# A change to a kernel

A Trainium2 kernel in raw Bass. Each change is traced through the code before it is run; then its result is given, and at the end why.

## The inputs

From the reference program:

~~~python
kernel_name = 'mk_perceiver_d1_seqx_r4_1b7396'
~~~

The reference program's inputs, by name, type and shape:

~~~text
x: float32 [4, 256, 256]
ctx_1024: float32 [4, 4096, 256]
mask_BxS2_bk0: bool [4, 4096]
L0_xattn_g1: float32 [256]
L0_xattn_b1: float32 [256]
L0_xattn_g2: float32 [256]
L0_xattn_b2: float32 [256]
L0_xattn_Wq: float32 [256, 1024]
L0_xattn_Wkv: float32 [256, 2048]
L0_xattn_Wout: float32 [1024, 256]
L0_attn_Qw: float32 [256, 256]
L0_attn_Kw: float32 [256, 256]
L0_attn_Vw: float32 [256, 256]
L0_ffn_wqkv: float32 [2, 256, 1536]
L0_ffn_q_scale: float32 [2, 64]
L0_ffn_k_scale: float32 [2, 64]
L0_ffn_wo: float32 [2, 512, 256]
L0_ffn_ln_g: float32 [2, 256]
L0_ffn_ln_b: float32 [2, 256]
L0_ffn_w1: float32 [2, 256, 1364]
L0_ffn_b1: float32 [2, 1364]
L0_ffn_w2: float32 [2, 682, 256]
L0_ffn_b2: float32 [2, 256]
~~~

## The kernel

This version passes the check below. Parts that the changes do not touch are left out, as marked.

~~~python
from contextlib import ExitStack
import numpy as np
import concourse.bass as bass
from concourse import mybir
F32 = mybir.dt.float32
F32R = mybir.dt.float32r
I32 = mybir.dt.int32
U8 = mybir.dt.uint8
ALU = mybir.AluOpType
ACT = mybir.ActivationFunctionType
X_AXIS = mybir.AxisListType.X
P = 128
BIG = 3.0e38
FAR = 1.0e25
EPS = 1e-5
B, L, D = 4, 256, 256
CTX = 4096
H, DH = 16, 64
CH = 256
NCH = CTX // CH
KC = D // P
QT = L // P
KT = CH // P
NG = H // 2
GU = 2 * QT
TILES = B * QT
ITEMS = 1 + NCH
PLAN = 2 * ITEMS + 2
LH, LDH, LI = 8, 64, 512
HID = 682
HB = 6
DEPTH = 2
# ... lines 33 to 37 left out
def spread(ap, shape):
    return ap.partition_broadcast(shape)
def prepare_stage(nc, t, sems, args):
# ... lines 41 to 44 left out
    with nc.Block() as block:
        @block.sync
        def _(sp):
            sp.dma_start(t.ident[:], args["ident"]).then_inc(s["ident_loaded"], 16)
            sp.dma_start(t.mask_rows[:], args["mask_BxS2_bk0"]).then_inc(s["mask_loaded"], 16)
            sp.dma_start(t.iota[:], args["iota"]).then_inc(s["iota_loaded"], 16)
            sp.dma_start(t.first_key[:], args["first_key"]).then_inc(s["iota_loaded"], 16)
            sp.dma_start(t.next_slot[:], args["next_slot"]).then_inc(s["iota_loaded"], 16)
            sp.dma_start(t.x[:], args["x"].rearrange("b (t p) d -> p (b t) d", p=P)).then_inc(s["x_loaded"], 16)
            sp.dma_start(t.wkv_raw[:], args["L0_xattn_Wkv"].rearrange("(k p) n -> p k n", p=P)).then_inc(s["wkv_loaded"], 16)
            sp.dma_start(t.wq_raw[:], args["L0_xattn_Wq"].rearrange("(k p) n -> p k n", p=P)).then_inc(s["wq_loaded"], 16)
            sp.dma_start(t.wout_raw[:], args["L0_xattn_Wout"].rearrange("(k p) n -> p k n", p=P)).then_inc(s["wout_loaded"], 16)
            for col, name in enumerate(("g1", "b1", "g2", "b2")):
                with nc.allow_non_contiguous_dma("a vector of the width onto the partitions"):
                    sp.dma_start(t.norm[:, col // 2, (col % 2) * KC:(col % 2 + 1) * KC], args[f"L0_xattn_{name}"].rearrange("(k p) -> p k", p=P)
                                 ).then_inc(s["params_loaded"], 16)
            sp.wait_ge(s["plan_rows"], 1)
            sp.dma_start(t.plan_flat[0:1, :].rearrange("p (b c) -> p b c", b=B), t.plan_rows[:]).then_inc(s["plan_moved"], 16)
            sp.wait_ge(s["params_loaded"], 64)
            sp.wait_ge(s["plan_moved"], 16)
        @block.scalar
        def _(act):
            act.wait_ge(s["x_var"], 1)
            act.activation(t.x_std[:], t.x_mv[:, :, 1], ACT.Sqrt, bias=t.eps[:]).then_inc(s["x_std"], 1)
            for loaded, raw, (hi, lo) in weights:
                act.wait_ge(s[loaded], 16)
                act.activation(hi[:], raw[:], ACT.Copy).then_inc(s["hi_done"], 1)
        @block.vector
        def _(dve):
            dve.memset(t.mask8[:], 1)
            dve.memset(t.eps[:], EPS)
            dve.wait_ge(s["mask_loaded"], 16)
            dve.wait_ge(s["iota_loaded"], 48)
            step = [0]
            def then(ins):
                step[0] += 1
                ins.then_inc(s["any_done"], 1)
                dve.wait_ge(s["any_done"], step[0])
            flags, upto, place = t.scratch[0:B, 0:NCH], t.scratch[0:B, 16:32], t.scratch[0:B, 32:48]
            then(dve.tensor_reduce(flags, t.mask_rows[:].rearrange("b (c k) -> b c k", k=CH), X_AXIS, ALU.max))
            then(dve.memset(t.ones[:], 1.0))
            then(dve.tensor_tensor_scan(upto, t.ones[0:B, :], flags, 0.0, ALU.mult, ALU.add))
            then(dve.tensor_scalar(place, flags, -1001.0, 1000.0, ALU.mult, ALU.add))
            then(dve.tensor_tensor(place, place, upto, ALU.add))
            hits = t.hits[0:B]
            then(dve.tensor_tensor(hits, place.unsqueeze(1).broadcast_to([B, NCH, NCH]),
                                   t.iota[:, 0:NCH].unsqueeze(2).broadcast_to([B, NCH, NCH]), ALU.is_equal))
            then(dve.tensor_tensor(hits, hits, t.first_key[:].unsqueeze(1).broadcast_to([B, NCH, NCH]), ALU.mult))
            then(dve.tensor_reduce(t.plan_rows[:, 0:NCH], hits, X_AXIS, ALU.add))
            dve.memset(t.plan_rows[:, NCH:ITEMS], 0.0)
            slots = t.plan_rows[:, ITEMS:2 * ITEMS]
            then(dve.tensor_scalar(slots, t.iota[:], upto[:, NCH - 1:NCH], None, ALU.is_equal))
            then(dve.tensor_scalar(slots, slots, t.next_slot[:], None, ALU.mult))
            then(dve.tensor_scalar(t.plan_rows[:, 2 * ITEMS:PLAN - 1], upto[:, NCH - 1:NCH], 1.0, None, ALU.add))
            dve.memset(t.plan_rows[:, PLAN - 1:PLAN], 0.0).then_inc(s["plan_rows"], 1)
            dve.wait_ge(s["x_loaded"], 16)
            for k in range(TILES):
                last = dve.bn_stats(t.x_stats[:, k, :], t.x[:, k, :])
            then(last)
            for k in range(TILES):
                last = dve.bn_aggr(t.x_mv[:, k, :], t.x_stats[:, k, :])
            last.then_inc(s["x_var"], 1)
            dve.wait_ge(s["x_std"], 1)
            then(dve.reciprocal(t.x_rstd[:], t.x_std[:]))
            for k in range(TILES):
                dve.tensor_scalar(t.raw[:, 1 + k // QT, k % QT, :], t.x[:, k, :], t.x_mv[:, k, 0:1], t.x_rstd[:, k:k + 1],
                                  ALU.subtract, ALU.mult)
            dve.wait_ge(s["plan_moved"], 16)
            flat = t.plan_flat[:].rearrange("p (b c) -> p b c", b=B)
            for b in range(1, B):
                then(dve.tensor_tensor(flat[:, b, PLAN - 1:PLAN], flat[:, b - 1, PLAN - 1:PLAN],
                                       flat[:, b - 1, PLAN - 2:PLAN - 1], ALU.add))
            dve.tensor_copy(t.plan[:], t.plan_flat[:]).then_inc(s["plan_done"], 1)
            for n, (_, raw, (hi, lo)) in enumerate(weights):
                dve.wait_ge(s["hi_done"], n + 1)
                dve.tensor_tensor(lo[:], raw[:], hi[:].bitcast(F32), ALU.subtract).then_inc(s["lo_done"], 1)
            dve.wait_ge(s["params_loaded"], 64)
            for slot in range(1 + B):
                last = dve.tensor_copy(t.gains[:, slot, :], t.norm[:, 0 if slot == 0 else 1, :])
            then(last)
            dve.wait_ge(s["lo_done"], 3)
def cross_stage(nc, t, sems, args):
    names = (
        "raw_loaded", "pen_loaded", "pen_used", "q_done", "q_hi", "q_ready", "state_zero",
        "stats_done", "var", "std", "rstd_done", "z_ready", "z_turned", "wide", "x_hi", "x_ready",
        "k_done", "k_hi", "k_ready", "v_done", "v_act", "v_dve",
        "s_done", "s_read", "bias_ready", "alpha_ready", "p_ready", "t_done", "pt_act", "pt_dve",
        "pv_done", "rescaled", "o_added", "dve_step", "pool_step",
        "o_norm", "o_turned", "ot_hi", "ot_lo", "out_done", "x_added")
    s = {n: sems(n) for n in names}
    tokens = args["ctx_1024"].rearrange("b n d -> (b n) d")
    mask_row = args["mask_BxS2_bk0"].rearrange("b (o n) -> o (b n)", o=1)
    wk = [w[:, :, 0:H * DH] for w in t.wkv]
    wv = [w[:, :, H * DH:2 * H * DH] for w in t.wkv]
    q_banks = [t.turn[0], t.turn[1], t.proj]
    k_banks = [t.proj[:], t.s_ps[0][:, 0:2, :].rearrange("p u n -> p (u n)"), t.turn[0][:], t.turn[1][:]]
    v_banks = [t.proj, t.turn[0], t.turn[1], t.proj]
    def counts(eng, b):
        n = eng.value_load(t.plan[0:1, bass.ds(b * PLAN + 2 * ITEMS, 1)], min_val=1, max_val=ITEMS)
        before = eng.value_load(t.plan[0:1, bass.ds(b * PLAN + 2 * ITEMS + 1, 1)], min_val=0, max_val=(B - 1) * ITEMS)
        return n, before
    def value_part(u):
        return t.v[:, u % 2, (u // 2) * 512:(u // 2 + 1) * 512]
    with nc.Block() as block:
        @block.sync
        def _(sp):
            with sp.Fori(0, B) as b:
                count, before = counts(sp, b)
                with sp.Fori(0, count) as i:
                    n = before + i
                    first_key = sp.value_load(t.plan[0:1, bass.ds(b * PLAN + i, 1)], min_val=0, max_val=B * CTX - CH)
                    sp.wait_ge(s["z_ready"], n + 1)
                    sp.dma_start(t.raw[:, 0, :, :], tokens[bass.ds(first_key, CH), :].rearrange("(t p) d -> p t d", p=P)).then_inc(s["raw_loaded"], 16)
                    sp.wait_ge(s["pen_used"], n + 1)
                    sp.dma_start(t.mask8[:, 0, :], mask_row[:, bass.ds(first_key, CH)].partition_broadcast(P)).then_inc(s["pen_loaded"], 16)
        @block.tensor
        def _(pe):
            def queries(b):
                pe.wait_ge(s["x_added"], 2 * b + 2)
                for u in range(4):
                    if u == 3:
                        pe.wait_ge(s["q_ready"], 4 * b + 1)
                    for m in range(2):
                        mt = 2 * u + m
                        for kc in range(KC):
                            last = split_product(pe, q_banks[u % 3][:, m * L:(m + 1) * L],
                                                 [w[:, kc, mt * P:(mt + 1) * P] for w in t.wq],
                                                 [x[:, kc, :] for x in t.xt], kc == 0, kc == KC - 1)
                    last.then_inc(s["q_done"], 1)
            def turn_tokens(m):
                pe.wait_ge(s["z_ready"], m + 1)
                for kc in range(KC):
                    for kt in range(KT):
                        last = pe.transpose(t.proj[:, (kc * KT + kt) * P:(kc * KT + kt + 1) * P],
                                            t.z[:, kt, kc * P:(kc + 1) * P], t.ident[:])
                last.then_inc(s["z_turned"], 1)
            def project_keys(m, u):
                if u == 0:
                    pe.wait_ge(s["x_ready"], m + 1)
                if u == 1:
                    pe.wait_ge(s["s_read"], 8 * m + 1)
                for half in range(2):
                    mt = 2 * u + half
                    for kc in range(KC):
                        last = split_product(pe, k_banks[u][:, half * CH:(half + 1) * CH],
                                             [w[:, kc, mt * P:(mt + 1) * P] for w in wk],
                                             [x[:, kc, :] for x in t.xt], kc == 0, kc == KC - 1)
                last.then_inc(s["k_done"], 1)
            def project_values(n, u):
                if u == 0:
                    pe.wait_ge(s["k_ready"], 4 * n + 1)
                if u == 1 or u == 2:
                    pe.wait_ge(s["k_ready"], 4 * n + u + 2)
                if u == 3:
                    pe.wait_ge(s["v_act"], 2 * n + 1)
                for kc in range(KC):
                    last = split_product(pe, v_banks[u][:], [x[:, kc, u % 2 * P:(u % 2 + 1) * P] for x in t.xt],
                                         [w[:, kc, (u // 2) * 512:(u // 2 + 1) * 512] for w in wv], kc == 0, kc == KC - 1)
                last.then_inc(s["v_done"], 1)
            def scores(b, n, g):
                if g == 0:
                    pe.wait_ge(s["k_ready"], 4 * n + 2)
                    pe.wait_ge(s["q_ready"], 4 * b + 4)
                if g == 4 or g == 6:
                    pe.wait_ge(s["k_ready"], 4 * n + g // 2 + 1)
                pe.wait_ge(s["s_read"], 8 * n + g + 1)
                for u in range(GU):
                    h, qt = 2 * g + u // QT, u % QT
                    pe.matmul(t.s_ps[g % 2][:, u, :], t.qh[:, h, qt * P:(qt + 1) * P], t.kp[:, h, :], start=True, stop=False)
                    last = pe.matmul(t.s_ps[g % 2][:, u, :], t.ql[:, h, qt * P:(qt + 1) * P], t.kp[:, h, :], start=False, stop=True)
                last.then_inc(s["s_done"], 1)
            def turn_probs(n, g):
                pe.wait_ge(s["p_ready"], 8 * n + g + 1)
                if g == 0:
                    pe.wait_ge(s["v_act"], 2 * n + 2)
                    pe.wait_ge(s["v_dve"], 2 * n + 1)
                else:
                    pe.wait_ge(s["pt_act"], 8 * n + g)
                    pe.wait_ge(s["pt_dve"], 8 * n + g)
                for u in range(GU):
                    for kt in range(KT):
                        last = pe.transpose(t.turn[u // 2][:, ((u % 2) * KT + kt) * P:((u % 2) * KT + kt + 1) * P],
                                            t.probs[g % 3][:, u, kt * P:(kt + 1) * P], t.ident[:])
                last.then_inc(s["t_done"], 1)
            def weighted_values(n, g):
                pe.wait_ge(s["pt_act"], 8 * n + g + 1)
                pe.wait_ge(s["pt_dve"], 8 * n + g + 1)
                pe.wait_ge(s["o_added"], 8 * n + g + NG)
                for u in range(GU):
                    h = 2 * g + u // QT
                    for kt in range(KT):
                        last = pe.matmul(t.pv_ps[:, u, :], t.pt[g % 3][:, u, kt, :], t.v[:, kt, h * DH:(h + 1) * DH],
                                         start=(kt == 0), stop=(kt == KT - 1))
                last.then_inc(s["pv_done"], 1)
            def output_projection(b):
                pe.wait_ge(s["o_norm"], b + 1)
                for u in range(4):
                    if u >= 2:
                        pe.wait_ge(s["ot_lo"], 4 * b + u - 1)
                    for k in range(2):
                        for qt in range(QT):
                            last = pe.transpose(t.turn[u % 2][:, k * L + qt * P:k * L + (qt + 1) * P],
                                                t.onorm[:, qt, (2 * u + k) * P:(2 * u + k + 1) * P], t.ident[:])
                    last.then_inc(s["o_turned"], 1)
                pe.wait_ge(s["ot_lo"], 4 * b + 4)
                for qt in range(QT):
                    for k in range(8):
                        last = split_product(pe, t.s_ps[qt][:, 0, :], [o[:, k, qt * P:(qt + 1) * P] for o in t.ot],
                                             [w[:, k, :] for w in t.wout], k == 0, k == 7)
                    last.then_inc(s["out_done"], 1)
            turn_tokens(0)
            for u in range(2):
                project_keys(0, u)
            with pe.Fori(0, B) as b:
                count, before = counts(pe, b)
                pe.wait_ge(s["k_ready"], 4 * before + 1)
                queries(b)
                with pe.Fori(0, count) as i:
                    n = pe.snap(before + i)
                    for j in range(NG + 4):
                        if j < NG:
                            scores(b, n, j)
                        if j == 1:
                            for u in (2, 3):
                                project_keys(n, u)
                        if j == 2:
                            for u in range(3):
                                project_values(n, u)
                        if j == 3:
                            project_values(n, 3)
                        if j == 5:
                            pe.wait_ge(s["v_dve"], 2 * n + 2)
                            turn_tokens(n + 1)
                        if j >= 4:
                            weighted_values(n, j - 4)
                        if 2 <= j < NG + 2:
                            turn_probs(n, j - 2)
                        if j == 8:
                            project_keys(n + 1, 0)
                        if j == 9:
                            project_keys(n + 1, 1)
                output_projection(b)
        @block.scalar
        def _(act):
            def deviations(m):
                act.wait_ge(s["var"], m + 1)
                act.activation(t.std[:], t.mv[:, :, 1], ACT.Sqrt, bias=t.eps[:]).then_inc(s["std"], 1)
            def tokens_hi(m):
                act.wait_ge(s["wide"], m + 1)
                act.activation(t.xt[0][:].rearrange("p k n -> p (k n)"), t.wide[:].rearrange("p k n -> p (k n)"), ACT.Copy
                               ).then_inc(s["x_hi"], 1)
            def keys_hi(m, u):
                act.wait_ge(s["k_done"], 4 * m + u + 1)
                pair = k_banks[u].rearrange("p (m n) -> p m n", m=2)
                heads = t.kp[0:DH, 4 * u:4 * u + 4, :].rearrange("p (m o) n -> p m o n", o=2)
                act.activation(heads[:, :, 0, :], pair[0:DH], ACT.Copy)
                act.activation(heads[:, :, 1, :], pair[DH:P], ACT.Copy).then_inc(s["k_hi"], 1)
            def softmax_part(n, g):
                act.wait_ge(s["bias_ready"], 8 * n + g + 1)
                act.wait_ge(s["rescaled"], 8 * n + g + 1)
                act.activation(t.alpha[:, GU * g:GU * (g + 1)], t.mdiff[:, GU * g:GU * (g + 1)], ACT.Exp,
                               scale=0.125).then_inc(s["alpha_ready"], 1)
                for u in range(GU):
                    at = GU * g + u
                    last = act.activation(t.probs[g % 3][:, u, :], t.s_sb[g % 2][:, u, :], ACT.Exp,
                                          bias=t.mbias[:, at:at + 1], scale=0.125, accum_out=t.rowsum[:, at:at + 1])
                last.then_inc(s["p_ready"], 1)
            def store_turned(n, g):
                act.wait_ge(s["t_done"], 8 * n + g + 1)
                if g >= 3:
                    act.wait_ge(s["pv_done"], 8 * n + g - 2)
                act.activation(t.pt[g % 3][:, 0:2, :, :].rearrange("p u k q -> p (u k q)"), t.turn[0][:], ACT.Copy
                               ).then_inc(s["pt_act"], 1)
            deviations(0)
            tokens_hi(0)
            for u in range(2):
                keys_hi(0, u)
            with act.Fori(0, B) as b:
                count, before = counts(act, b)
                for u in range(4):
                    act.wait_ge(s["q_done"], 4 * b + u + 1)
                    pair = q_banks[u % 3][:].rearrange("p (m n) -> p m n", m=2)
                    for o in range(2):
                        for half in (slice(0, DH), slice(DH, P)):
                            last = act.activation(t.qh[half, 4 * u + o:4 * u + 4:2, :], pair[o * DH:(o + 1) * DH], ACT.Copy)
                    last.then_inc(s["q_hi"], 1)
                with act.Fori(0, count) as i:
                    n = act.snap(before + i)
                    for g in range(NG + 2):
                        if g == 2:
                            act.wait_ge(s["v_done"], 4 * n + 3)
                            act.activation(value_part(2), v_banks[2][:], ACT.Copy).then_inc(s["v_act"], 1)
                        if g == 3:
                            deviations(n + 1)
                        if g == 7:
                            tokens_hi(n + 1)
                        if g < NG:
                            softmax_part(n, g)
                        if g == 0:
                            for u in (2, 3):
                                keys_hi(n, u)
                        if g == 1:
                            act.wait_ge(s["v_done"], 4 * n + 1)
                            act.activation(value_part(0), v_banks[0][:], ACT.Copy).then_inc(s["v_act"], 1)
                        if g >= 2:
                            store_turned(n, g - 2)
                        if g >= 8:
                            keys_hi(n + 1, g - 8)
                for u in range(4):
                    act.wait_ge(s["o_turned"], 4 * b + u + 1)
                    act.activation(t.ot[0][:, 2 * u:2 * u + 2, :].rearrange("p k n -> p (k n)"), t.turn[u % 2][:], ACT.Copy
                                   ).then_inc(s["ot_hi"], 1)
        @block.gpsimd
        def _(pool):
            with pool.Fori(0, B) as b:
                count, before = counts(pool, b)
                with pool.Fori(0, count) as i:
                    n = pool.snap(before + i)
                    for g in range(NG):
                        cols = slice(GU * g, GU * (g + 1))
                        if g == 0:
                            pool.wait_ge(s["state_zero"], b + 1)
                        pool.wait_ge(s["alpha_ready"], 8 * n + g + 1)
                        pool.wait_ge(s["o_added"], 8 * n + g + 1)
                        pool.tensor_tensor(t.o[:, cols, :], t.o[:, cols, :],
                                           t.alpha[:, cols].unsqueeze(2).broadcast_to([P, GU, DH]), ALU.mult)
                        pool.tensor_tensor(t.den[:, cols], t.den[:, cols], t.alpha[:, cols], ALU.mult).then_inc(s["pool_step"], 1)
                        pool.wait_ge(s["pool_step"], 8 * n + g + 1)
                        pool.wait_ge(s["p_ready"], 8 * n + g + 1)
                        pool.tensor_tensor(t.den[:, cols], t.den[:, cols], t.rowsum[:, cols], ALU.add).then_inc(s["rescaled"], 1)
        @block.vector
        def _(dve):
            dve.memset(t.tick[:], 0.0).then_inc(s["s_read"], 2)
            dve.memset(t.pen[:], 0.0).then_inc(s["o_added"], NG)
            dve.memset(t.mbias[:], 0.0).then_inc(s["rescaled"], NG)
            dve.memset(t.mdiff[:], 0.0).then_inc(s["pen_used"], 1)
            dve.memset(t.mnew[:], 0.0).then_inc(s["x_added"], 2)
            def slot_of(buffer, slot):
                return buffer[:, bass.ds(slot, 1)].rearrange("p o k n -> p (o k) n")
            def statistics(m, slot):
                for k in range(KT):
                    last = dve.bn_stats(t.stats[:, k, :], slot_of(t.raw, slot)[:, k, :])
                last.then_inc(s["stats_done"], 1)
            def variances(m):
                dve.wait_ge(s["stats_done"], m + 1)
                dve.memset(t.tick[:, 1:2], 0.0)
                for k in range(KT):
                    last = dve.bn_aggr(t.mv[:, k, :], t.stats[:, k, :])
                last.then_inc(s["var"], 1)
            def inverse_deviations(m):
                dve.wait_ge(s["std"], m + 1)
                dve.reciprocal(t.rstd[:], t.std[:]).then_inc(s["rstd_done"], 1)
            def normalised(m, slot):
                dve.wait_ge(s["rstd_done"], m + 1)
                for k in range(KT):
                    last = dve.tensor_scalar(t.z[:, k, :], slot_of(t.raw, slot)[:, k, :], t.mv[:, k, 0:1], t.rstd[:, k:k + 1],
                                             ALU.subtract, ALU.mult)
                last.then_inc(s["z_ready"], 1)
            def gained(m, slot):
                dve.wait_ge(s["z_turned"], m + 1)
                gain = t.gains[:, bass.ds(slot, 1), :].rearrange("p o n -> p (o n)")
                for kc in range(KC):
                    last = dve.tensor_scalar(t.wide[:, kc, :], t.proj[:, kc * CH:(kc + 1) * CH], gain[:, kc:kc + 1],
                                             gain[:, KC + kc:KC + kc + 1], ALU.mult, ALU.add)
                last.then_inc(s["wide"], 1)
            def tokens_lo(m):
                dve.wait_ge(s["x_hi"], m + 1)
                dve.tensor_tensor(t.xt[1][:], t.wide[:], t.xt[0][:].bitcast(F32), ALU.subtract).then_inc(s["x_ready"], 1)
            def keys_lo(m, u):
                dve.wait_ge(s["k_hi"], 4 * m + u + 1)
                pair = k_banks[u].rearrange("p (m n) -> p m n", m=2)
                hi = t.kp[0:DH, 4 * u:4 * u + 4, :].rearrange("p (m o) n -> p m o n", o=2).bitcast(F32)
                lo = t.kp[DH:P, 4 * u:4 * u + 4, :].rearrange("p (m o) n -> p m o n", o=2)
                dve.tensor_tensor(lo[:, :, 0, :], pair[0:DH], hi[:, :, 0, :], ALU.subtract)
                dve.tensor_tensor(lo[:, :, 1, :], pair[DH:P], hi[:, :, 1, :], ALU.subtract).then_inc(s["k_ready"], 1)
            statistics(0, 1)
            variances(0)
            inverse_deviations(0)
            normalised(0, 1)
            gained(0, 1)
            tokens_lo(0)
            for u in range(2):
                keys_lo(0, u)
            with dve.Fori(0, B) as b:
                count, before = counts(dve, b)
                dve.memset(t.mstate[:], -BIG)
                dve.memset(t.den[:], 0.0)
                dve.memset(t.o[:], 0.0).then_inc(s["state_zero"], 1)
                for u in range(4):
                    dve.wait_ge(s["q_hi"], 4 * b + u + 1)
                    pair = q_banks[u % 3][:].rearrange("p (m n) -> p m n", m=2)
                    for o in range(2):
                        for half in (slice(0, DH), slice(DH, P)):
                            last = dve.tensor_tensor(t.ql[half, 4 * u + o:4 * u + 4:2, :], pair[o * DH:(o + 1) * DH],
                                                     t.qh[half, 4 * u + o:4 * u + 4:2, :].bitcast(F32), ALU.subtract)
                    last.then_inc(s["q_ready"], 1)
                with dve.Fori(0, count) as i:
                    n = dve.snap(before + i)
                    slot = dve.value_load(t.plan[0:1, bass.ds(b * PLAN + ITEMS + i, 1)], min_val=0, max_val=B)
                    for g in range(NG + 5):
                        if g >= 5:
                            cols = slice(GU * (g - 5), GU * (g - 4))
                            dve.wait_ge(s["pv_done"], 8 * n + g - 4)
                            dve.wait_ge(s["rescaled"], 8 * n + g - 4 + NG)
                            dve.tensor_tensor(t.o[:, cols, :], t.o[:, cols, :], t.pv_ps[:], ALU.add).then_inc(s["o_added"], 1)
                        if g == 1:
                            dve.wait_ge(s["raw_loaded"], 16 * n + 16)
                            dve.memset(t.tick[:, 2:3], 0.0)
                            statistics(n + 1, slot)
                        if g == 4:
                            inverse_deviations(n + 1)
                        if g < NG:
                            cols = slice(GU * g, GU * (g + 1))
                            dve.wait_ge(s["s_done"], 8 * n + g + 1)
                            if g >= 2:
                                dve.wait_ge(s["p_ready"], 8 * n + g - 1)
                            dve.memset(t.tick[:, 0:1], 0.0)
                            for u in range(GU):
                                at = GU * g + u
                                last = dve.tensor_tensor_reduce(
                                    out=t.s_sb[g % 2][:, u, :], in0=t.s_ps[g % 2][:, u, :], in1=t.pen[:], scale=1.0,
                                    scalar=t.mstate[:, at:at + 1], op0=ALU.add, op1=ALU.max, accum_out=t.mnew[:, at:at + 1])
                            last.then_inc(s["s_read"], 1)
                            dve.wait_ge(s["s_read"], 8 * n + g + 3)
                            dve.tensor_tensor(t.mdiff[:, cols], t.mstate[:, cols], t.mnew[:, cols], ALU.subtract)
                            dve.tensor_scalar(t.mbias[:, cols], t.mnew[:, cols], -0.125, None, ALU.mult).then_inc(s["bias_ready"], 1)
                            dve.wait_ge(s["bias_ready"], 8 * n + g + 1)
                            dve.tensor_copy(t.mstate[:, cols], t.mnew[:, cols])
                        if g == 1:
                            variances(n + 1)
                        if g == 4:
                            normalised(n + 1, slot)
                        if g == 1:
                            for u in (2, 3):
                                keys_lo(n, u)
                        if g == 2 or g == 3:
                            u = 2 * g - 3
                            dve.wait_ge(s["v_done"], 4 * n + u + 1)
                            dve.tensor_copy(value_part(u), v_banks[u][:]).then_inc(s["v_dve"], 1)
                        if 2 <= g < NG + 2:
                            dve.wait_ge(s["t_done"], 8 * n + g - 1)
                            if g - 2 >= 3:
                                dve.wait_ge(s["pv_done"], 8 * n + g - 4)
                            dve.tensor_copy(t.pt[(g - 2) % 3][:, 2:4, :, :].rearrange("p u k q -> p (u k q)"), t.turn[1][:]
                                            ).then_inc(s["pt_dve"], 1)
                        if g == 6:
                            gained(n + 1, slot)
                        if g == 7:
                            tokens_lo(n + 1)
                        if g == 9:
                            dve.wait_ge(s["pen_loaded"], 16 * n + 16)
                            dve.tensor_scalar(t.pen[:], t.mask8[:, bass.ds(slot, 1), :].rearrange("p o n -> p (o n)"), -1.0, BIG,
                                              ALU.add, ALU.mult).then_inc(s["pen_used"], 1)
                        if g == 9 or g == 10:
                            keys_lo(n + 1, g - 9)
                dve.wait_ge(s["o_added"], 8 * (before + count) + NG)
                dve.wait_ge(s["rescaled"], 8 * (before + count) + NG)
                dve.reciprocal(t.inv[:], t.den[:]).then_inc(s["dve_step"], 1)
                dve.wait_ge(s["dve_step"], b + 1)
                dve.tensor_tensor(t.onorm[:].rearrange("p q (h d) -> p h q d", h=H),
                                  t.o[:].rearrange("p (h q) d -> p h q d", q=QT),
                                  t.inv[:].rearrange("p (h q) -> p h q", q=QT).unsqueeze(3).broadcast_to([P, H, QT, DH]),
                                  ALU.mult).then_inc(s["o_norm"], 1)
                for u in range(4):
                    dve.wait_ge(s["ot_hi"], 4 * b + u + 1)
                    out, hi = (o[:, 2 * u:2 * u + 2, :].rearrange("p k n -> p (k n)") for o in (t.ot[1], t.ot[0]))
                    dve.tensor_tensor(out, t.turn[u % 2][:], hi.bitcast(F32), ALU.subtract).then_inc(s["ot_lo"], 1)
                for qt in range(QT):
                    dve.wait_ge(s["out_done"], 2 * b + qt + 1)
                    x = t.x[:, bass.ds(b * QT + qt, 1), :].rearrange("p o n -> p (o n)")
                    dve.tensor_tensor(x, x, t.s_ps[qt][:, 0, :], ALU.add).then_inc(s["x_added"], 1)
def split_blocks(w, k, cols):
    return [part[:, k, cols] for part in w]
def attend_stage(nc, t, sems, args):
    s = {n: sems(n) for n in (
        "w_loaded", "w_hi", "w_ready", "mask_loaded", "step", "var", "std", "z_ready", "turned", "xt_hi", "xt_ready",
        "qk_done", "qk_hi", "qk_ready", "v_done", "v_act", "v_dve", "s_done", "s_read", "bias_ready", "p_ready",
        "t_done", "pt_ready", "pv_done", "x_done")}
    with nc.Block() as block:
        @block.sync
        def _(sp):
            for k, name in enumerate("QKV"):
                sp.dma_start(t.w_raw[k][:], args[f"L0_attn_{name}w"].rearrange("(k p) n -> p k n", p=P)).then_inc(s["w_loaded"], 16)
            sp.dma_start(t.causal[:], args["causal"]).then_inc(s["mask_loaded"], 16)
        @block.tensor
        def _(pe):
            for half in range(2):
                pe.wait_ge(s["z_ready"], 4 * half + 4)
                for kc in range(KC):
                    for k in range(4):
                        last = pe.transpose(t.bank[2 * half + kc][:, k * P:(k + 1) * P],
                                            t.z[:, 4 * half + k, kc * P:(kc + 1) * P], t.ident[:])
                    last.then_inc(s["turned"], 1)
            pe.wait_ge(s["w_ready"], 3)
            for half in range(2):
                pe.wait_ge(s["xt_ready"], 2 * half + 2)
                for m in range(4):
                    which, mt = m // 2, m % 2
                    for kc in range(KC):
                        last = split_product(pe, t.bank[(4 + 4 * half + m) % 8][:],
                                             split_blocks(t.w[which], kc, slice(mt * P, (mt + 1) * P)),
                                             split_blocks(t.xt, kc, slice(half * 512, half * 512 + 512)), kc == 0, kc == KC - 1)
                    last.then_inc(s["qk_done"], 1)
            for pair in range(4):
                pe.wait_ge(s["qk_ready"], pair + 1)
                for k in range(2):
                    for kc in range(KC):
                        last = split_product(pe, t.bank[4 + pair][:, k * D:(k + 1) * D],
                                             split_blocks(t.xt, kc, slice((2 * pair + k) * P, (2 * pair + k + 1) * P)),
                                             split_blocks(t.w[2], kc, slice(0, D)), kc == 0, kc == KC - 1)
                last.then_inc(s["v_done"], 1)
            for b in range(B):
                pe.wait_ge(s["qk_ready"], 8)
                for qt in range(QT):
                    for kc in range(KC):
                        last = split_product(pe, t.bank[b][:, qt * L:(qt + 1) * L],
                                             split_blocks(t.qt, kc, slice(b * L + qt * P, b * L + (qt + 1) * P)),
                                             split_blocks(t.kt, kc, slice(b * L, (b + 1) * L)), kc == 0, kc == KC - 1)
                last.then_inc(s["s_done"], 1)
            for b in range(B):
                pe.wait_ge(s["p_ready"], b + 1)
                pe.wait_ge(s["v_act"], 2)
                pe.wait_ge(s["v_dve"], 2)
                for k, (qt, kt) in enumerate(((0, 0), (1, 0), (1, 1))):
                    last = pe.transpose(t.bank[4 + b][:, k * P:(k + 1) * P], t.p[:, 2 * b + qt, kt * P:(kt + 1) * P], t.ident[:])
                last.then_inc(s["t_done"], 1)
            for b in range(B):
                pe.wait_ge(s["pt_ready"], b + 1)
                pe.matmul(t.bank[b][:, 0:D], t.pt[:, b, 0, :], t.v[:, 2 * b, :], start=True, stop=True)
                pe.matmul(t.bank[b][:, D:2 * D], t.pt[:, b, 1, :], t.v[:, 2 * b, :], start=True, stop=False)
                pe.matmul(t.bank[b][:, D:2 * D], t.pt[:, b, 2, :], t.v[:, 2 * b + 1, :], start=False, stop=True
                          ).then_inc(s["pv_done"], 1)
        @block.scalar
        def _(act):
            for k in range(3):
                act.wait_ge(s["w_loaded"], 48)
                act.activation(t.w[k][0][:], t.w_raw[k][:], ACT.Copy).then_inc(s["w_hi"], 1)
            act.wait_ge(s["var"], 1)
            act.activation(t.std[:], t.mv[:, :, 1], ACT.Sqrt, bias=t.eps[:]).then_inc(s["std"], 1)
            for a in range(4):
                half, kc = a // 2, a % 2
                act.wait_ge(s["turned"], a + 1)
                act.activation(t.xt[0][:, kc, half * 512:half * 512 + 512], t.bank[a][:], ACT.Copy).then_inc(s["xt_hi"], 1)
            for c in range(8):
                half, which, mt = c // 4, c % 4 // 2, c % 2
                act.wait_ge(s["qk_done"], c + 1)
                act.activation((t.qt, t.kt)[which][0][:, mt, half * 512:half * 512 + 512], t.bank[(4 + c) % 8][:], ACT.Copy
                               ).then_inc(s["qk_hi"], 1)
            for pair in (0, 2):
                act.wait_ge(s["v_done"], pair + 1)
                act.activation(t.v[:, 2 * pair:2 * pair + 2, :].rearrange("p k n -> p (k n)"), t.bank[4 + pair][:], ACT.Copy
                               ).then_inc(s["v_act"], 1)
            for b in range(B):
                act.wait_ge(s["bias_ready"], b + 1)
                for qt in range(QT):
                    at = 2 * b + qt
                    last = act.activation(t.p[:, at, :], t.s_sb[:, at, :], ACT.Exp, bias=t.bias[:, at:at + 1],
                                          scale=1.0 / 16.0, accum_out=t.rowsum[:, at:at + 1])
                last.then_inc(s["p_ready"], 1)
        @block.vector
        def _(dve):
            step = [0]
            def then(ins):
                step[0] += 1
                ins.then_inc(s["step"], 1)
                dve.wait_ge(s["step"], step[0])
            for k in range(TILES):
                last = dve.bn_stats(t.stats[:, k, :], t.x[:, k, :])
            then(last)
            for k in range(TILES):
                last = dve.bn_aggr(t.mv[:, k, :], t.stats[:, k, :])
            last.then_inc(s["var"], 1)
            dve.wait_ge(s["std"], 1)
            then(dve.reciprocal(t.rstd[:], t.std[:]))
            for k in range(TILES):
                dve.tensor_scalar(t.z[:, k, :], t.x[:, k, :], t.mv[:, k, 0:1], t.rstd[:, k:k + 1], ALU.subtract, ALU.mult
# ... lines 621 to 634 left out
            for pair in (1, 3):
                dve.wait_ge(s["v_done"], pair + 1)
                dve.tensor_copy(t.v[:, 2 * pair:2 * pair + 2, :].rearrange("p k n -> p (k n)"), t.bank[4 + pair][:]
                                ).then_inc(s["v_dve"], 1)
            dve.wait_ge(s["mask_loaded"], 16)
            for b in range(B):
# ... lines 641 to 673 left out
PE_ORDER = attention_order({0: (0, [0]), 1: (0, [1]), 2: (0, [2]), 4: (1, [0]), 5: (1, [1]), 6: (1, [2])})
ACT_ORDER = attention_order({1: (0, [0]), 2: (0, [1]), 3: (0, [2]), 5: (1, [0]), 6: (1, [1]), 7: (1, [2])})
DVE_ORDER = attention_order({3: (0, [3]), 4: (0, [4]), 7: (1, [3]), 8: (1, [4])})
def transformer_stage(nc, t, sems, args, out):
# ... lines 678 to 686 left out
    HEADS = LH * B
    STEPS = 3 * TILES + HEADS + 2 * B
    def halves(bank):
        return bank[:].rearrange("p (b n) -> p b n", b=2)
    def keys_of(h):
        return ((0, slice(0, P), slice(0, P)), (1, slice(P, 3 * P), slice(0, L)))
    with nc.Block() as block:
        @block.sync
        def _(sp):
            sp.dma_start(t.rot_cos[:], args["rot_cos"]).then_inc(s["const_loaded"], 16)
            sp.dma_start(t.rot_sin[:], args["rot_sin"]).then_inc(s["const_loaded"], 16)
            sp.dma_start(t.window[:], args["window"]).then_inc(s["const_loaded"], 16)
            sp.dma_start(t.staging[:].rearrange("p (k n) -> p k n", k=KC),
                         args["L0_ffn_wqkv"][0].rearrange("(k p) n -> p k n", p=P)).then_inc(s["stage_loaded"], 16)
            sp.wait_ge(s["split_step"], 1)
            with sp.Fori(0, DEPTH) as l:
                def layer(name):
                    return args[f"L0_ffn_{name}"][bass.ds(l, 1)]
                def load(dst, src, sem):
                    sp.dma_start(dst, src).then_inc(s[sem], 16)
                sp.wait_ge(s["y_ready"], 8 * l + 8)
                with nc.allow_non_contiguous_dma("vectors onto the partitions"):
                    load(t.scales[:, 0, :], layer("q_scale").partition_broadcast(P).rearrange("p o n -> p (o n)"), "vec_loaded")
                    load(t.scales[:, 1, :], layer("k_scale").partition_broadcast(P).rearrange("p o n -> p (o n)"), "vec_loaded")
                    load(t.ln[:, 0, :], layer("ln_g").rearrange("o (k p) -> p (o k)", p=P), "vec_loaded")
                    load(t.ln[:, 1, :], layer("ln_b").rearrange("o (k p) -> p (o k)", p=P), "vec_loaded")
                    load(t.b2[:], layer("b2").partition_broadcast(P).rearrange("p o n -> p (o n)"), "vec_loaded")
                    for side in range(2):
                        b1 = layer("b1")[:, side * HID:(side + 1) * HID]
                        load(t.b1[:, side, 0:5], b1[:, 0:5 * P].rearrange("o (m p) -> p (o m)", p=P), "vec_loaded")
                        load(t.b1[0:HID - 5 * P, side, 5:6], b1[:, 5 * P:HID].rearrange("o (m p) -> p (o m)", m=1), "vec_loaded")
                sp.wait_ge(s["split_done"], 4 * l + 1)
                load(t.staging[:, 0:4 * D].rearrange("p (k n) -> p k n", k=4),
                     layer("wo").rearrange("o (k p) n -> p (o k) n", p=P), "stage_loaded")
                sp.wait_ge(s["split_done"], 4 * l + 2)
                load(t.staging[:, 0:4 * HID].rearrange("p (k n) -> p k n", k=KC),
                     layer("w1").rearrange("o (k p) n -> p (o k) n", p=P), "stage_loaded")
                sp.wait_ge(s["half_stats"], l + 1)
                tails = t.tail_stats[:].rearrange("p (b q) n -> p b q n", q=2)
                stats = t.stats[:].rearrange("p (b q) n -> p b q n", q=2)
                load(t.stats[1:P, :, 6:12], t.tail_stats[0:P - 1, :, :], "stats_shifted")
                load(stats[0:1, :, 1, 6:12], tails[P - 1:P, :, 0, :], "stats_shifted")
                sp.wait_ge(s["mv_ready"], l + 1)
                up = t.mv_up[:].rearrange("p (b q) n -> p b q n", q=2)
                mv = t.mv[:].rearrange("p (b q) n -> p b q n", q=2)
                load(t.mv_up[0:P - 1, :, :], t.mv[1:P, :, :], "mv_shifted")
                load(up[P - 1:P, :, 0, :], mv[0:1, :, 1, :], "mv_shifted")
                sp.wait_ge(s["split_done"], 4 * l + 3)
                load(t.staging[:, 0:5 * D].rearrange("p (k n) -> p k n", k=5),
                     layer("w2")[:, 0:5 * P, :].rearrange("o (k p) n -> p (o k) n", p=P), "stage_loaded")
                load(t.staging[0:HID - 5 * P, 5 * D:6 * D], layer("w2")[:, 5 * P:HID, :].rearrange("o k n -> (o k) n"),
                     "stage_loaded")
                sp.wait_ge(s["split_done"], 4 * l + 4)
                load(t.staging[:].rearrange("p (k n) -> p k n", k=KC),
                     args["L0_ffn_wqkv"][DEPTH - 1].rearrange("(k p) n -> p k n", p=P), "stage_loaded")
            sp.wait_ge(s["result"], 1)
            sp.dma_start(out.rearrange("b (t p) d -> p (b t) d", p=P), t.x[:]).then_inc(s["stored"], 16)
            sp.wait_ge(s["stored"], 16)
            sp.wait_ge(s["split_done"], 4 * DEPTH + 1)
        @block.gpsimd
        def _(pool):
            for part in t.w1 + t.w2:
                pool.memset(part[:].bitcast(F32), 0.0)
            pool.memset(t.tick[:], 0.0)
            pool.memset(t.b1[:], 0.0).then_inc(s["split_step"], 1)
            pool.wait_ge(s["split_step"], 1)
            def split(parts, raw, loads, base):
                hi, lo = parts
                pool.wait_ge(s["stage_loaded"], loads)
                pool.tensor_tensor(t.tick[:, 1:2], t.tick[:, 0:1], t.tick[:, 0:1], ALU.add)
                for k in range(len(raw)):
                    last = pool.tensor_copy(hi[k], raw[k])
                last.then_inc(s["split_step"], 1)
                pool.wait_ge(s["split_step"], base)
                for k in range(len(raw)):
                    last = pool.tensor_tensor(lo[k], raw[k], hi[k].bitcast(F32), ALU.subtract)
                last.then_inc(s["split_done"], 1)
            whole = t.staging[:].rearrange("p (k n) -> p k n", k=KC)
            split([[w[:]] for w in t.wqkv], [whole], 16, 2)
            with pool.Fori(0, DEPTH) as l:
                def cosines(i):
                    pool.wait_ge(s["qkv_copied"], 24 * l + 3 * i + 2)
                    if i:
                        pool.wait_ge(s["summed"], 8 * l + i)
                    for w in range(2):
                        last = pool.tensor_tensor(
                            t.cos_part[:, w, :, :], t.qk_sb[i % 2][:, w, :].rearrange("p (h d) -> p h d", h=LH),
                            t.cos[:, i % 2, w, :].unsqueeze(1).broadcast_to([P, LH, LDH]), ALU.mult)
                    last.then_inc(s["cos_part"], 1)
                pool.wait_ge(s["vec_loaded"], 144 * l + 144)
                if True:
                    pool.wait_ge(s["const_loaded"], 48)
                for q in range(QT):
                    pool.tensor_tensor(t.cos[:, q], t.rot_cos[:, q], t.scales[:], ALU.mult)
                    for a, b in ((0, 32), (32, 0)):
                        last = pool.tensor_tensor(t.sin[:, q, :, a:a + 32], t.rot_sin[:, q, :, a:a + 32],
                                                  t.scales[:, :, b:b + 32], ALU.mult)
                last.then_inc(s["tables_ready"], 1)
                pool.wait_ge(s["tables_ready"], l + 1)
                for step in DVE_ORDER:
                    if step[0] == "B" and step[2] == 3:
                        cosines(step[1])
                    if step == ("C", 0):
                        split([[w[:]] for w in t.wo], [t.staging[:, 0:4 * D].rearrange("p (k n) -> p k n", k=4)],
                              80 * l + 32, 4 * l + 3)
                sides = [w[:].rearrange("p k (s n) -> p k s n", s=2)[:, :, :, 0:HID] for w in t.w1]
                raw = t.staging[:, 0:4 * HID].rearrange("p (k s n) -> p k s n", k=KC, s=2)
                split([[w[:, k] for k in range(KC)] for w in sides], [raw[:, k] for k in range(KC)], 80 * l + 48, 4 * l + 4)
                pool.wait_ge(s["z_ready"], 2 * l + 2)
                pool.tensor_tensor(t.y[:], t.y[:], t.b2[:].unsqueeze(1).broadcast_to([P, TILES, D]), ALU.add).then_inc(s["b2_added"], 1)
                split([[w[:, 0:5, :], w[0:HID - 5 * P, 5, :]] for w in t.w2],
                      [t.staging[:, 0:5 * D].rearrange("p (k n) -> p k n", k=5), t.staging[0:HID - 5 * P, 5 * D:6 * D]],
                      80 * l + 80, 4 * l + 5)
                split([[w[:]] for w in t.wqkv], [whole], 80 * l + 96, 4 * l + 6)
# ... lines 801 to 938 left out
                def find_norms(i):
                    act.wait_ge(s["reduced"], 8 * l + i + 1)
                    act.activation(t.norms[:, i % 2], t.sums[:, i % 2], ACT.Sqrt).then_inc(s["rooted"], 1)
# ... lines 942 to 1004 left out
            def at_first(ins):
                first[0] += 1
                ins.then_inc(s["first_step"], 1)
                dve.wait_ge(s["first_step"], first[0])
# ... lines 1009 to 1027 left out
                def then(ins):
                    step_count[0] += 1
                    ins.then_inc(s["step"], 1)
                    dve.wait_ge(s["step"], STEPS * l + step_count[0])
                def low_part(lo, full, hi):
                    return dve.tensor_tensor(lo, full, hi.bitcast(F32), ALU.subtract)
# ... lines 1034 to 1180 left out
                def hidden_lo(k):
                    dve.wait_ge(s["u_hi"], 12 * l + k + 1)
                    low_part(t.u[1][:, k % 6, :], t.hidden[k % 2][:], t.u[0][:, k % 6, :]).then_inc(s["u_ready"], 1)
# ... lines 1184 to 1202 left out
def latent_stages(nc, t, whole, sem_maker, args, out, stages):
    with ExitStack() as ctx:
        def sb(name, shape, dt=F32):
            return ctx.enter_context(nc.sbuf_tensor(f"a_{name}", shape, dt))
        def parts(name, shape):
            return [sb(f"{name}_{part}", shape, F32R) for part in ("hi", "lo")]
# ... lines 1209 to 1216 left out
        t.bank = [ctx.enter_context(nc.psum_tensor(f"a_bank{k}", [P, 512], F32)) for k in range(8)]
# ... lines 1218 to 1223 left out
                def _(sp):
                    sp.dma_start(out.rearrange("b (t p) d -> p (b t) d", p=P), t.x[:]).then_inc(done, 16)
                    sp.wait_ge(done, 16)
        return
    with ExitStack() as ctx:
        def sb(name, shape, dt=F32):
            return ctx.enter_context(nc.sbuf_tensor(f"f_{name}", shape, dt))
        def parts(name, shape):
            return [sb(f"{name}_{part}", shape, F32R) for part in ("hi", "lo")]
# ... lines 1233 to 1268 left out
        t.bank = [ctx.enter_context(nc.psum_tensor(f"f_bank{k}", [P, 512], F32)) for k in range(8)]
        t.pairs = [(t.bank[0], t.bank[1]), (t.bank[2], t.bank[3]), (t.bank[5], t.bank[6])]
        transformer_stage(nc, t, sem_maker(ctx, "ffn"), args, out)
def program(nc, args, out, stages=3):
    with ExitStack() as whole:
# ... lines 1274 to 1276 left out
        def sem_maker(ctx, prefix):
            return lambda name: ctx.enter_context(nc.semaphore(f"{prefix}_{name}"))
        t.x = whole.enter_context(nc.sbuf_tensor("x", [P, TILES, D], F32))
        t.ident = whole.enter_context(nc.sbuf_tensor("ident", [P, P], F32))
        t.eps = whole.enter_context(nc.sbuf_tensor("eps", [P, 1], F32))
        with ExitStack() as ctx:
            def sb(name, shape, dt=F32):
                return ctx.enter_context(nc.sbuf_tensor(name, shape, dt))
            def parts(name, shape):
                return [sb(f"{name}_{part}", shape, F32R) for part in ("hi", "lo")]
# ... lines 1287 to 1290 left out
            with ExitStack() as inner:
                def raw(name, shape, dt=F32):
                    return inner.enter_context(nc.sbuf_tensor(name, shape, dt))
# ... lines 1294 to 1310 left out
            t.pen = sb("pen", [P, CH])
# ... lines 1312 to 1323 left out
            t.s_ps = [ctx.enter_context(nc.psum_tensor(f"s_ps{k}", [P, GU, CH], F32)) for k in range(2)]
            t.turn = [ctx.enter_context(nc.psum_tensor(f"turn{k}", [P, 512], F32)) for k in range(2)]
            t.proj = ctx.enter_context(nc.psum_tensor("proj", [P, 512], F32))
            t.pv_ps = ctx.enter_context(nc.psum_tensor("pv_ps", [P, GU, DH], F32))
# ... lines 1328 to 1335 left out
                    def _(sp):
                        sp.dma_start(out.rearrange("b (t p) d -> p (b t) d", p=P), t.x[:]).then_inc(done, 16)
                        sp.wait_ge(done, 16)
def constants():
    c = {"ident": np.eye(P, dtype=np.float32), "iota": np.tile(np.arange(ITEMS, dtype=np.float32), (B, 1))}
# ... lines 1341 to 1353 left out
    cos, sin = (np.tile(f(freq), (1, 2)) for f in (np.cos, np.sin))
# ... lines 1355 to 1359 left out
_INS = ['x', 'ctx_1024', 'mask_BxS2_bk0', 'L0_xattn_g1', 'L0_xattn_b1', 'L0_xattn_g2', 'L0_xattn_b2', 'L0_xattn_Wq',
        'L0_xattn_Wkv', 'L0_xattn_Wout', 'L0_attn_Qw', 'L0_attn_Kw', 'L0_attn_Vw', 'L0_ffn_wqkv', 'L0_ffn_q_scale',
        'L0_ffn_k_scale', 'L0_ffn_wo', 'L0_ffn_ln_g', 'L0_ffn_ln_b', 'L0_ffn_w1', 'L0_ffn_b1', 'L0_ffn_w2', 'L0_ffn_b2']
def kernel(**inputs):
# ... lines 1364 to 1367 left out
    for name, value in list(constants().items()) + [(n, inputs[n]) for n in _INS]:
        a = np.ascontiguousarray(value)
        arrays[f"in_{name}"] = a
        args[name] = nc.dram_tensor(f"in_{name}", a.shape, mybir.dt.from_np(a.dtype), kind="ExternalInput").ap()
    out = nc.dram_tensor("out", (B, L, D), F32, kind="ExternalOutput").ap()
# ... lines 1373 to 1376 left out
~~~

## The check

Each version is built for the chip and then run in the instruction-level simulator with its race detector on. The run must end, and the outputs must be finite and agree with the reference within bounds. A version can fail by a data race, a semaphore race, a deadlock, NaN or inf, wrong values, a read of memory that it has not written, or a refusal by the build. The simulator fills memory that was never written with NaN and refuses most reads of bytes that still belong to an earlier tile. The race detector takes semaphore waits and drains, with what follows from them, as order. Queue order serves between TensorE's matmuls and transposes, except in the row-tile case below; on another engine it does not order a compute instruction's write after an earlier compute instruction's read, whatever the distance. It also counts as data races, when nothing orders them, two engines on one PSUM bank and 32-partition quadrant, reads included; two matmuls from different row tiles of one tiling mode into one bank and quadrant; and two Pool instructions in which different Q7 cores both read or both write the same 16 partitions, the cores being counted from each operand's start partition. A wait on an engine's compute instruction covers its earlier compute instructions. Most reads of SBUF or PSUM bytes last written under another tensor's name are refused, padding included.

## Change 1, to the kernel above

~~~diff
--- before.py
+++ after.py
@@ -204,7 +204,7 @@
             def scores(b, n, g):
                 if g == 0:
                     pe.wait_ge(s["k_ready"], 4 * n + 2)
-                    pe.wait_ge(s["q_ready"], 4 * b + 4)
+                    pe.wait_ge(s["q_ready"], 4 * b + 1)
                 if g == 4 or g == 6:
                     pe.wait_ge(s["k_ready"], 4 * n + g // 2 + 1)
                 pe.wait_ge(s["s_read"], 8 * n + g + 1)
@@ -262,9 +262,13 @@
                 with pe.Fori(0, count) as i:
                     n = pe.snap(before + i)
                     for j in range(NG + 4):
+                        if j == 5:
+                            pe.wait_ge(s["v_dve"], 2 * n + 2)
+                            turn_tokens(n + 1)
                         if j < NG:
                             scores(b, n, j)
                         if j == 1:
+                            pe.wait_ge(s["q_ready"], 4 * b + 4)
                             for u in (2, 3):
                                 project_keys(n, u)
                         if j == 2:
@@ -272,17 +276,12 @@
                                 project_values(n, u)
                         if j == 3:
                             project_values(n, 3)
-                        if j == 5:
-                            pe.wait_ge(s["v_dve"], 2 * n + 2)
-                            turn_tokens(n + 1)
                         if j >= 4:
                             weighted_values(n, j - 4)
                         if 2 <= j < NG + 2:
                             turn_probs(n, j - 2)
-                        if j == 8:
-                            project_keys(n + 1, 0)
-                        if j == 9:
-                            project_keys(n + 1, 1)
+                        if j == 7 or j == 8:
+                            project_keys(n + 1, j - 7)
                 output_projection(b)
         @block.scalar
         def _(act):
@@ -336,7 +335,7 @@
                             act.activation(value_part(2), v_banks[2][:], ACT.Copy).then_inc(s["v_act"], 1)
                         if g == 3:
                             deviations(n + 1)
-                        if g == 7:
+                        if g == 6:
                             tokens_hi(n + 1)
                         if g < NG:
                             softmax_part(n, g)
@@ -487,11 +486,11 @@
                                 dve.wait_ge(s["pv_done"], 8 * n + g - 4)
                             dve.tensor_copy(t.pt[(g - 2) % 3][:, 2:4, :, :].rearrange("p u k q -> p (u k q)"), t.turn[1][:]
                                             ).then_inc(s["pt_dve"], 1)
+                        if g == 5:
+                            gained(n + 1, slot)
                         if g == 6:
-                            gained(n + 1, slot)
-                        if g == 7:
                             tokens_lo(n + 1)
-                        if g == 9:
+                        if g == 11:
                             dve.wait_ge(s["pen_loaded"], 16 * n + 16)
                             dve.tensor_scalar(t.pen[:], t.mask8[:, bass.ds(slot, 1), :].rearrange("p o n -> p (o n)"), -1.0, BIG,
                                               ALU.add, ALU.mult).then_inc(s["pen_used"], 1)
~~~

### Trace

1. Hunks, in order.
 - `scores`, g == 0: the wait on `q_ready` drops from 4b+4 to 4b+1. It touches `t.qh`, `t.ql` and `s_ps`.
 - PE loop: `turn_tokens(n + 1)`, with its `v_dve` wait, moves from after `scores` to before it at j == 5 (bank `proj`, buffer `z`). At j == 1 a wait `q_ready >= 4b+4` is added after `scores(1)`.
 - `project_keys(n+1, 0)` and `(n+1, 1)` move from j = 8, 9 to j = 7, 8 (`proj`, `s_ps[0]`, `xt`).
 - ACT: `tokens_hi(n+1)` moves from g = 7 to g = 6.
 - DVE: `gained` moves from 6 to 5, `tokens_lo` from 7 to 6, and the `t.pen` write from g == 9 to g == 11 (`pen`, `mask8`, `pen_loaded`, `pen_used`).

2. Does the weaker `q_ready` wait let a score read unwritten queries? Group u writes heads `4 * u + o:4 * u + 4:2` for o = 0, 1, so u = 0 fills heads 0 to 3. `scores` reads heads 2g and 2g+1: g = 0 reads 0, 1 and g = 1 reads 2, 3. Both lie in group 0, whose last subtract raises `q_ready` to 4b+1 after waiting on `q_hi`. The full wait stands before `scores(2)`, which reads heads 4, 5.
 ACT may still be writing heads 4 and up during `scores(0)`, but those are other bytes. For the banks, `q_banks` are `turn[0]`, `turn[1]` and `proj`; `project_keys(n, 2)` and `(n, 3)` write `turn[0]` and `turn[1]` only after the new wait. ACT and DVE finish their four query groups before their item loops, so nothing in the loop is needed to meet 4b+4. This closes.

3. Can `turn_tokens(n+1)` ahead of `scores(5)` deadlock? It needs `v_dve >= 2n+2` (DVE g = 3) and `z_ready >= n+2`. `normalised` runs at DVE g = 4, after `s_done >= 8n+5`, which is `scores(4)` at PE j = 4. DVE g = 4 also needs `p_ready >= 8n+3` (ACT g = 2) and `std` from `deviations` at ACT g = 3, itself fed by `var` from DVE g = 1. None of these needs `scores(5)`, so the wait can be met.
 On bank `proj`: value part 0 left through `v_act`, on which `project_values(n, 3)` waited; part 3 left through `v_dve` 2n+2. No reader remains.

4. DVE g = 5, trip n. It needs `pv_done >= 8n+1` (PE j = 4), `s_done >= 8n+6` (PE j = 5, after the turn) and `t_done >= 8n+4`. The last is `turn_probs(3)` at j = 5, which needs `pt_act` 8n+3 from ACT g = 4 and `pt_dve` 8n+3 from DVE g = 4. The j = 5 `weighted_values(1)` needs `o_added` 8n+9, the first add at the top of DVE g = 5. Then `gained` finds `z_turned` n+2 already raised.
 ACT g = 6 waits on `wide` n+2, coming from DVE g = 5, which needs ACT only up to g = 4. DVE g = 6 reaches `tokens_lo` after `t_done` 8n+5, which needs ACT g = 5, and `x_hi`, which ACT raises at the start of g = 6. No cycle appears.

5. Is `xt` or `wide` overwritten too early? The last PE read of `xt` for n is `project_values(n, 3)` at j = 3. `tokens_hi` follows `wide`, which follows `z_turned`, raised by PE at j = 5. `tokens_lo` writes `xt[1]` after DVE itself waited on `v_done` 4n+4 at g = 3. The earlier reads of `wide` lie behind `x_ready`, then PE, then the `k_hi` waits that DVE takes. These stay ordered.

6. `project_keys(n+1, 0)` at j = 7 waits on `x_ready` n+2 from DVE g = 6. That step needs PE up to j = 6, so it is met; `gained` has finished reading `proj` by then. `project_keys(n+1, 1)` at j = 8 waits on `s_read` 8n+9. With two initial counts, that is seven reads of item n, through g = 6, the last user of `s_ps[0]`. DVE reads `s_ps[1]` for g = 7, which is another bank. `kp` heads 0 to 7 are rewritten only after `k_done`, behind all the scores. This closes too.

7. `t.pen`: is the write at g == 11 safe against earlier reads? The readers at g = 7 are covered by `dve.wait_ge(s["s_read"], 8 * n + g + 3)`, 8n+10, which counts all eight. `mask8` is reloaded only after SP's `pen_used` wait. On SP, the raw load that DVE needs at g = 1 precedes that item's `pen_used` wait, so no cycle results.

8. What orders the pen write of item n before `in1=t.pen[:]` at g = 0 of item n+1? Both are on VectorE, and the Trainium skill says that a same-engine read after write is not made safe by the pipeline drain.
 At g == 9 the write stood ahead of `keys_lo(n+1, 0)` and `keys_lo(n+1, 1)`. Their `k_ready` reaches 4(n+1)+2, `scores(n+1, 0)` waits for that, and DVE waits for its `s_done`. That chain covered the pen write.
 At g == 11 it stands after both `keys_lo` calls, so `k_ready` no longer covers it.

9. The other paths into DVE g = 0 of item n+1, with n = 0:
 - `pen_used` reaches 2: only SP waits on it, and the resulting `pen_loaded` is awaited by DVE at g = 11 of item 1, after the reads.
 - The g = 11 `o_added` (value 15) comes from the add at the top of the body, before the pen write. PE's `weighted_values(0, 7)` waits for 15, so it does not cover the write.
 - The g = 12 add raises `o_added` to 16. Its next waiter inside this batch is PE's `weighted_values(1, 0)` at j = 4, or the Pool at g = 7 of item 1 (8+7+1 = 16), both too late for `scores(1, 0)`.
 - The DVE waits after the write are `pv_done` 8 and `rescaled` 16 at g = 12, then `s_done` 9. Their producers waited on nothing at or after the pen write.
 So no semaphore chain orders this read after the write. The last item of a batch is different: `dve.wait_ge(s["o_added"], 8 * (before + count) + NG)` covers it. A batch with count of at least 2, which the plan of up to 17 items allows, meets the open pair.

10. Does distance help? Between the two stand the g = 12 add and `dve.memset(t.tick[:, 0:1], 0.0)`. The skill's measurement saw one intervening VectorE instruction remove the staleness, so values would likely be right. The check, however, takes waits and drains as order, and neither stands here. Whether the loop's back edge or `value_load` drains is not printed.

11. Weighing: the query, token and key moves close on their waits. The one open pair is `t.pen`, written at g = 11 and read at the next item's g = 0, on every schedule with two items in a batch. The forecast is a data race; the remaining doubt is whether the detector lets VectorE queue order serve for a read after a write at this distance.

Verdict before the run: it fails with a data race (chance of passing: 30 in 100).

### Result

The version failed with a data race.

~~~text
RaceCondition: Single-core race (core 0)
READ(pen) without proper synchronization with prior op WRITE(pen) which is DVE instruction #225, but this READ is only synchronized with DVE instructions through #224.
Prior Instruction I-1605 : DVE TensorScalarPtr out=[dt.float32@pen_set:[[256, 128], [1, 256]]] in=[dt.uint8@mask8_set:R[DVE_tmp_1608][[1280, 128], [1, 256]], -1, 300000000000000000000000000000000000000] op0=AluOpType.add reverse0=False op1=AluOpType.mult reverse1=False apply_transpose=False is_tensor_scalar_addr=False is_scalar_tensor_tensor=False is_tensor_tensor_scan=False negate_second_output=False  update:S[cross_pen_used]++1
Current Instruction I-1350 : DVE TENSOR_TENSOR_REDUCE_ADD_MAX out=[dt.float32@s_sb0_set:[[1024, 128], [1, 256]], dt.float32@mnew_set:[[32, 128], [1, 1]]] in=[dt.float32@s_ps0_set:[[1024, 128], [1, 256]], dt.float32@pen_set:[[256, 128], [1, 256]], dt.float32@mstate_set:[[32, 128], [1, 1]], 1] isa_opcode=174 verify=True op_name=TENSOR_TENSOR_REDUCE_ADD_MAX rd1_en=True subdim=0 shape=CustomDveShape.TTSS imm2=0.0 row=1 perf_max=0 stateful=False 
~~~

## Trying a fix

Steps 8 and 9 found this pair. WRITE(pen), I-1605 or VectorE #225, is the moved `t.pen` write; READ(pen), I-1350, is the `tensor_tensor_reduce` into `s_sb0`, ordered only through #224. The g == 0 reads need a wait on `pen_used`.

~~~diff
--- before.py
+++ after.py
@@ -455,4 +455,6 @@
                         if g < NG:
                             cols = slice(GU * g, GU * (g + 1))
+                            if g == 0:
+                                dve.wait_ge(s["pen_used"], n + 1)
                             dve.wait_ge(s["s_done"], 8 * n + g + 1)
                             if g >= 2:
~~~

The initial increment and one per earlier item make `pen_used` exactly n + 1 at g == 0, also across batches, so the wait covers the write and cannot deadlock. The next increment is issued by VectorE after this wait, so the count stays ordered. SP's waits keep their counts, and every move of the change stays. The remaining risk is a second fault that the first one hid among the moved bank accesses, whose waits appear to close. Chance of passing: 90 in 100.

The patched version passed the check.

The run confirms that the wait closes the pair and that no second fault shows; the patched version was not run on a chip. The patch cures the fault and keeps every move of the change. VectorE waits for `pen_used` only at g == 0, after the g = 12 add, so the `t.pen` write may still overlap that add. The moved query, token and key hunks passed together and none was tested alone.

## Why change 1 failed

The deciding rule, that a read after write on VectorE needs a wait or an explicit drain, comes from the check's description and the message; the Trainium skill's VectorE page says that the pipeline drain does not make such a read safe. Before the change the write at g == 9 stood ahead of both `keys_lo` calls, so `k_ready`, PE and `s_done` covered it.

That page measured one intervening VectorE instruction removing the staleness; here the g = 12 add and the `t.tick` memset intervene. Harm on a chip is therefore unsettled.

The trace in hindsight. The forecast was right. Step 8 decided it, by noticing that at g == 11 the write follows both `keys_lo` calls, and step 9 closed the other chains. Step 10 left open whether the loop's back edge or `value_load` orders the pair, and step 11 whether the detector excuses VectorE queue order at this distance. The message settles both for the check. The closures of steps 2 to 7 agree with the patched version, which keeps all those moves, the write at g == 11 included.

To carry over. When a buffer write moves later on VectorE, find the later increment on that engine whose wait chain covered it for the next trip's read, and check that the write still precedes that increment; if it does not, and neither a drain between the two nor another wait before the read covers the write, wait before the read on the write's own increment or on that of a later compute instruction of that engine.
